# A change to a kernel

A Trainium2 kernel in Tile for eight cores. Each change is traced through the code before it is run; then its result is given, and at the end why.

## The inputs

From the reference program:

~~~python
kernel_name = 'mk_seq_postln_d1_jaxref_r8_c61703'
_drawn_inputs = setup_float32
def setup_float32(seed: int=0):
    np.random.seed(seed)
    _w = jnp.asarray
    def _L0_attn_setup():
        import jax, jax.numpy as jnp
        import numpy as np
        D_MODEL = 256
        N_HEADS = 16
        HEAD_DIM = D_MODEL // N_HEADS
        ROPE_THETA = 10000.0
        BATCH = 2
        SEQ_LEN = 256
        def _apply_rope(x):
            S = x.shape[2]
            inv_freq = 1.0 / ROPE_THETA ** (jnp.arange(0, HEAD_DIM, 2, dtype=jnp.float32) / HEAD_DIM)
            t = jnp.arange(S, dtype=jnp.float32)
            freqs = jnp.outer(t, inv_freq)
            cos = jnp.cos(freqs)
            sin = jnp.sin(freqs)
            x1 = x[..., 0::2]
            x2 = x[..., 1::2]
            rot = jnp.stack([x1 * cos - x2 * sin, x1 * sin + x2 * cos], axis=-1)
            return rot.reshape(x.shape)
        key = jax.random.key(0)
        ks = jax.random.split(key, 5)
        scale = 1.0 / np.sqrt(D_MODEL)
        x = jax.random.normal(ks[0], (BATCH, SEQ_LEN, D_MODEL), dtype=jnp.float32)
        Wq = jax.random.normal(ks[1], (D_MODEL, D_MODEL), dtype=jnp.float32) * scale
        Wk = jax.random.normal(ks[2], (D_MODEL, D_MODEL), dtype=jnp.float32) * scale
        Wv = jax.random.normal(ks[3], (D_MODEL, D_MODEL), dtype=jnp.float32) * scale
        Wo = jax.random.normal(ks[4], (D_MODEL, D_MODEL), dtype=jnp.float32) * scale
        return {'x': x, 'Wq': Wq, 'Wk': Wk, 'Wv': Wv, 'Wo': Wo}
    _L0_attn_in = _L0_attn_setup()
    def _L0_ffn_setup():
        import jax, jax.numpy as jnp
        import numpy as np
        def _sparsify_2to4(h):
            B, S, I = h.shape
            g = h.reshape(B, S, I // 4, 4)
            a = jnp.abs(g)
            _, idx = jax.lax.top_k(a, 2)
            pos = jnp.arange(4)
            mask = (pos == idx[..., 0:1]) | (pos == idx[..., 1:2])
            return (g * mask.astype(g.dtype)).reshape(B, S, I)
        key = jax.random.key(0)
        k1, k2, k3, k4 = jax.random.split(key, 4)
        B, S, H, I = (4, 256, 256, 1024)
        x = jax.random.normal(k1, (B, S, H), dtype=jnp.float32)
        w_gate = jax.random.normal(k2, (H, I), dtype=jnp.float32) / np.sqrt(H)
        w_up = jax.random.normal(k3, (H, I), dtype=jnp.float32) / np.sqrt(H)
        w_down = jax.random.normal(k4, (I, H), dtype=jnp.float32) / np.sqrt(I)
        return {'x': x, 'w_gate': w_gate, 'w_up': w_up, 'w_down': w_down}
    _L0_ffn_in = _L0_ffn_setup()
    _d = {'L0_attn_x': _L0_attn_in['x'], 'L0_attn_Wq': _L0_attn_in['Wq'], 'L0_attn_Wk': _L0_attn_in['Wk'], 'L0_attn_Wv': _L0_attn_in['Wv'], 'L0_attn_Wo': _L0_attn_in['Wo'], 'L0_ffn_w_gate': _L0_ffn_in['w_gate'], 'L0_ffn_w_up': _L0_ffn_in['w_up'], 'L0_ffn_w_down': _L0_ffn_in['w_down']}
    _x0 = _d['L0_attn_x']
    _d['L0_attn_x'] = jax.random.normal(jax.random.fold_in(jax.random.key(0), 1), (8, 512, 256), dtype=_x0.dtype)
    del _x0
    return _d
def setup_float32(seed=0):
    import zlib
    import numpy as np
    out = dict(_drawn_inputs(seed))
    spreads = {}
    factors = {}
    for name, (base, spread) in spreads.items():
        noise = np.random.default_rng([zlib.crc32(name.encode()), seed]).standard_normal(out[name].shape)
        drawn = base * np.exp(spread * noise) if base else spread * noise
        out[name] = jnp.asarray(drawn.astype(out[name].dtype))
    for name, factor in factors.items():
        out[name] = (out[name] * factor).astype(out[name].dtype)
    return out
def setup_inputs():
    return {k: jnp.asarray(v).astype(jnp.bfloat16) for k, v in setup_float32(0).items()}
~~~

## The kernel

This version passes the check below.

~~~python
import ml_dtypes
import numpy as np
import concourse.bass as bass
from concourse import mybir
from concourse.libnrt import CoreAddress, get_dma_mask_from_physical, logical_to_physical_core_id
BF = mybir.dt.bfloat16
F32 = mybir.dt.float32
ALU = mybir.AluOpType
ACT = mybir.ActivationFunctionType
S, D, NH, HD, I = 512, 256, 16, 16, 1024
NB = 4
def input_shard_spec():
    return {"L0_attn_x": (("core_a", "core_b", "hbm"), None, None)}
def _tables():
    inv = 1.0 / 10000.0 ** (np.arange(0, HD, 2, dtype=np.float64) / HD)
    ang = np.arange(S, dtype=np.float64)[None, :] * inv[:, None]
    cos = np.repeat(np.cos(ang), 2, axis=0)
    sin = np.repeat(np.sin(ang), 2, axis=0)
    rope = np.tile(np.concatenate([cos, sin], 0), (4, 1))
    d = np.zeros((32, 32))
    for j in range(8):
        e, o = 2 * j, 2 * j + 1
        ke = [(e, 1.0), (16 + o, -1.0)]
        ko = [(16 + e, 1.0), (o, 1.0)]
        for src, v in ke:
            d[src, e] += v
            d[src, 16 + o] -= v
        for src, v in ko:
            d[src, o] += v
            d[src, 16 + e] += v
    dd = np.zeros((128, 128))
    for h in range(4):
        dd[32 * h : 32 * h + 32, 32 * h : 32 * h + 32] = d
    return np.concatenate([np.eye(128), dd, rope], 1).astype(ml_dtypes.bfloat16)
def kernel(tc, ins, outs):
    nc = tc.nc
    x, out = ins["L0_attn_x"], outs[0]
    P = 128
    import contextlib
    with contextlib.ExitStack() as st:
        cst = st.enter_context(tc.sbuf_pool(name="cst", bufs=1))
        wk = st.enter_context(tc.sbuf_pool(name="wk", bufs=4))
        pp = st.enter_context(tc.sbuf_pool(name="pp", bufs=1))
        pS = st.enter_context(tc.psum_pool(name="pS", bufs=2))
        pG = st.enter_context(tc.psum_pool(name="pG", bufs=1))
        tab = nc.inline_tensor(_tables(), name="tabs")
        consts = cst.tile([P, 768], BF, name="consts")
        ident, dmat, rope = consts[:, 0:128], consts[:, 128:256], consts[:, 256:768]
        xs = cst.tile([P, NB, D], BF, name="xs")
        wq = cst.tile([P, 2, D], BF, name="wq")
        wkk = cst.tile([P, 2, D], BF, name="wkk")
        wv = cst.tile([P, 2, D], BF, name="wv")
        wo = cst.tile([P, 2, D], BF, name="wo")
        wg = cst.tile([P, 2, I], BF, name="wg")
        wu = cst.tile([P, 2, I], BF, name="wu")
        wd = cst.tile([P, 2, 4, D], BF, name="wd")
        def rows(nm):
            return ins["L0_" + nm][:, :].rearrange("(b p) d -> p b d", p=P)
        warm = cst.tile([P, S], BF, name="warm")
        nc.vector.memset(warm[:].bitcast(mybir.dt.uint32), 0)
        wps = pG.tile([P, S], F32, name="wps", tag="t")
        for k in range(9):
            nc.tensor.matmul(wps[:], warm[:, 0:P], warm[:], start=True, stop=True)
        nc.sync.dma_start(xs[:, 0], x[0, 0:P, :])
        nc.scalar.dma_start(consts[:, 0:256], tab[:, 0:256])
        nc.sync.dma_start(wkk[:], rows("attn_Wk"))
        nc.scalar.dma_start(wq[:], rows("attn_Wq"))
        nc.sync.dma_start(consts[:, 256:768], tab[:, 256:768])
        nc.sync.dma_start(wv[:], rows("attn_Wv"))
        nc.sync.dma_start(xs[:, 1:4], x[0, P:S, :].rearrange("(b p) d -> p b d", p=P))
        nc.sync.dma_start(wo[:], rows("attn_Wo"))
        nc.sync.dma_start(wg[:], rows("ffn_w_gate"))
        nc.sync.dma_start(wu[:], rows("ffn_w_up"))
        nc.sync.dma_start(wd[:], ins["L0_ffn_w_down"][:, :].rearrange("(a j r) h -> j a r h", j=P, r=4))
        vaug = cst.tile([P, NB, NH, HD + 1], BF, name="vaug")
        qm = cst.tile([P, 4, 4, S], BF, name="qm")
        U32 = mybir.dt.uint32
        nc.vector.memset(qm[:, :, :, 0:P].bitcast(U32), 0)
        nc.gpsimd.memset(qm[:, :, :, P:S].bitcast(U32), 0)
        nc.gpsimd.memset(vaug[:, :, :, HD : HD + 1], 1.0)
        kd = cst.tile([P, 4, S], BF, name="kd")
        mhalf = cst.tile([P, 1], F32, name="mhalf")
        nc.gpsimd.memset(mhalf[:], -0.5)
        xT = cst.tile([P, 2, S], BF, name="xT")
        wqT = cst.tile([P, 2, 2 * D], BF, name="wqT")
        wkT = cst.tile([P, 2, 2 * D], BF, name="wkT")
        wvT = cst.tile([P, 2, D], BF, name="wvT")
        woT = cst.tile([P, 2, D], BF, name="woT")
        def copy(eng, o, i):
            if eng is nc.scalar:
                eng.copy(o, i)
            else:
                eng.tensor_copy(o, i)
        def transpose_w(dst, src, blks, eng, tag="s"):
            n = len(blks)
            if tag == "s":
                ps = pS.tile([P, 2, 1024], BF, name="tps", tag="s")[:, :, 0 : n * P]
            else:
                ps = pG.tile([P, 2, 512], BF, name="tps", tag=tag)[:, :, 0 : n * P]
            for k, b in enumerate(blks):
                for ib in range(2):
                    nc.tensor.transpose(ps[:, ib, k * P : (k + 1) * P], src[:, b, ib * P : (ib + 1) * P], ident)
            if dst.shape[2] == 2 * n * P:
                for ib in range(2):
                    o4 = dst[:, ib].rearrange("p (h t r) -> p h t r", t=2, r=HD)
                    i4 = ps[:, ib].rearrange("p (h r) -> p h r", r=HD).unsqueeze(2).to_broadcast([P, NH, 2, HD])
                    copy(nc.scalar if ib else nc.vector, o4, i4)
            else:
                copy(eng, dst, ps)
        transpose_w(xT[:, :, 0:P], xs, [0], nc.vector)
        transpose_w(wkT, wkk, [0, 1], None)
        transpose_w(wqT, wq, [0, 1], None)
        ropeb = rope.rearrange("p (b q) -> p b q", b=NB)
        def proj0():
            sl = slice(0, P)
            rp = ropeb[:, 0:1, :].to_broadcast([P, 4, P])
            kps = pS.tile([P, 4, P], F32, name="kps", tag="s")
            for g in range(4):
                for ib in range(2):
                    nc.tensor.matmul(kps[:, g, :], wkT[:, ib, g * P : (g + 1) * P], xT[:, ib, sl], start=ib == 0, stop=ib == 1)
            kx = wk.tile([P, 4, P], BF, name="kx")
            nc.vector.tensor_mul(kx[:], kps[:], rp)
            qps = pS.tile([P, 4, P], F32, name="qps", tag="s")
            for g in range(4):
                for ib in range(2):
                    nc.tensor.matmul(qps[:, g, :], wqT[:, ib, g * P : (g + 1) * P], xT[:, ib, sl], start=ib == 0, stop=ib == 1)
            kps2 = pS.tile([P, 4, P], F32, name="kps2", tag="s")
            nc.tensor.matmul(kps2[:], dmat, kx[:], start=True, stop=True)
            nc.scalar.copy(kd[:, :, sl], kps2[:])
            qx = wk.tile([P, 4, P], BF, name="qx")
            nc.vector.tensor_mul(qx[:], qps[:], rp)
            for hl in range(4):
                r = slice(32 * hl, 32 * hl + 32)
                nc.vector.tensor_copy(qm[r, :, hl, sl], qx[r, :, :])
        R = S - P
        qxr = cst.tile([P, 4, R], BF, name="qxr")
        def proj_rest(g):
            kps = pG.tile([P, R], F32, name="kps", tag="g")
            for ib in range(2):
                nc.tensor.matmul(kps[:], wkT[:, ib, g * P : (g + 1) * P], xT[:, ib, P:S], start=ib == 0, stop=ib == 1)
            kx = wk.tile([P, R], BF, name="kxr")
            nc.vector.tensor_mul(kx[:], kps[:], rope[:, P:S])
            qps = pG.tile([P, R], F32, name="qps", tag="u")
            for ib in range(2):
                nc.tensor.matmul(qps[:], wqT[:, ib, g * P : (g + 1) * P], xT[:, ib, P:S], start=ib == 0, stop=ib == 1)
            kps2 = pG.tile([P, R], F32, name="kps2", tag="t")
            nc.tensor.matmul(kps2[:], dmat, kx[:], start=True, stop=True)
            nc.scalar.copy(kd[:, g, P:S], kps2[:])
            nc.vector.tensor_mul(qxr[:, g], qps[:], rope[:, P:S])
            if g % 2:
                gs = slice(g - 1, g + 1)
                for hl in range(4):
                    r = slice(32 * hl, 32 * hl + 32)
                    nc.sync.dma_start(qm[r, gs, hl, P:S], qxr[r, gs, :])
        def vproj(blk):
            sl = slice(blk * P, (blk + 1) * P)
            vps = pG.tile([P, D], F32, name="vps", tag="t")
            for ib in range(2):
                nc.tensor.matmul(vps[:], xT[:, ib, sl], wvT[:, ib, :], start=ib == 0, stop=ib == 1)
            nc.scalar.copy(vaug[:, blk, :, 0:HD], vps[:].rearrange("p (h r) -> p h r", h=NH))
        own = pp.tile([P, NB, D], BF, name="own")
        gat = pp.tile([P, NB, 8, D], BF, name="gat")
        def layernorm(ps, dst, tg, last=False):
            zb = wk.tile([P, D], BF, name="zb" + tg)
            stt = wk.tile([P, 6], F32, name="stt" + tg)
            mv = wk.tile([P, 2], F32, name="mv" + tg)
            rs = wk.tile([P, 1], F32, name="rs" + tg)
            ve = wk.tile([P, 1], F32, name="ve" + tg)
            nc.scalar.copy(zb[:], ps)
            nc.vector.bn_stats(stt[:], zb[:])
            nc.vector.bn_aggr(mv[:], stt[:])
            nc.vector.tensor_scalar_add(ve[:], mv[:, 1:2], 1e-5)
            nc.gpsimd.tensor_tensor(rs[:], ve[:], mhalf[:], ALU.pow)
            eng = nc.gpsimd if tg == "f" and not last else nc.vector
            eng.tensor_scalar(dst, zb[:], mv[:, 0:1], rs[:], ALU.subtract, ALU.mult)
        x1s, mids = {}, {}
        def attention(i):
            sl = slice(i * P, (i + 1) * P)
            pairs = [(g, kb) for g in range(4) for kb in range(i + 1)]
            twos = [pairs[n : n + 2] for n in range(0, len(pairs), 2)]
            lag = 2 if i == 0 else 1
            pts = {}
            def scores(two):
                sp = pS.tile([P, 2, 4, P], F32, name="sp", tag="s")
                for t, (g, kb) in enumerate(two):
                    nc.tensor.matmul(sp[:, t], kd[:, g, kb * P : (kb + 1) * P], qm[:, g, :, sl], start=True, stop=True)
                pt = wk.tile([P, 2, 4, P], BF, name="pt", bufs=12)
                nc.scalar.activation(pt[:], sp[:], ACT.Exp, scale=0.25)
                for t, (g, kb) in enumerate(two):
                    if kb == i:
                        nc.gpsimd.affine_select(
                            out=pt[:, t], in_=pt[:, t], pattern=[[0, 4], [1, P]], compare_op=ALU.is_ge,
                            fill=0.0, base=0, channel_multiplier=-1,
                        )
                    pts[g, kb] = pt[:, t]
            def pv(two):
                for g, kb in two:
                    if kb == i:
                        for hl in range(4):
                            h = 4 * g + hl
                            for k2 in range(i + 1):
                                nc.tensor.matmul(o[:, h], pts[g, k2][:, hl], vaug[:, k2, h], start=k2 == 0, stop=k2 == i)
            for n in range(len(twos) + lag):
                if n < len(twos):
                    scores(twos[n])
                    yield
                if n >= lag:
                    if n == lag:
                        o = pG.tile([P, NH, HD + 1], F32, name="o", tag="o")
                    pv(twos[n - lag])
                    yield
            rec = wk.tile([P, NH, 1], F32, name="rec")
            nc.vector.reciprocal(rec[:], o[:, :, HD : HD + 1])
            at = wk.tile([P, D], BF, name="at")
            nc.vector.tensor_mul(at[:].rearrange("p (h r) -> p h r", h=NH), o[:, :, 0:HD], rec[:].to_broadcast([P, NH, HD]))
            tp = pG.tile([P, 2, P], BF, name="tp", tag="o")
            for b in range(2):
                nc.tensor.transpose(tp[:, b], at[:, b * P : (b + 1) * P], ident)
            aT = wk.tile([P, 2, P], BF, name="aT")
            nc.vector.tensor_copy(aT[:], tp[:])
            z = pG.tile([P, D], F32, name="z", tag="o")
            for b in range(2):
                nc.tensor.matmul(z[:], aT[:, b], woT[:, b], start=b == 0, stop=False)
            for b in range(2):
                nc.tensor.matmul(z[:, b * P : (b + 1) * P], xT[:, b, sl], ident, start=False, stop=b == 1)
            x1 = wk.tile([P, D], BF, name="x1")
            layernorm(z[:], x1[:], "a")
            x1s[i] = x1
            yield
        def ffn(i):
            x1 = x1s[i]
            tp = pG.tile([P, 2, P], BF, name="tp2", tag="g")
            for b in range(2):
                nc.tensor.transpose(tp[:, b], x1[:, b * P : (b + 1) * P], ident)
            x1T = wk.tile([P, 2, P], BF, name="x1T")
            nc.scalar.copy(x1T[:], tp[:])
            yield
            h = wk.tile([P, 2, 4, P], BF, name="h")
            for jb in range(2):
                gps = pG.tile([P, 4, P], F32, name="gps", tag="g")
                ups = pG.tile([P, 4, P], F32, name="ups", tag="u")
                for ps, w in ((gps, wg), (ups, wu)):
                    for r in range(4):
                        for b in range(2):
                            lhs = w[:, b, jb * 512 + r : (jb + 1) * 512 : 4]
                            nc.tensor.matmul(ps[:, r], lhs, x1T[:, b], start=b == 0, stop=b == 1)
                th = wk.tile([P, 4, P], BF, name="th")
                nc.scalar.activation(th[:], gps[:], ACT.Tanh, scale=0.5)
                t1 = wk.tile([P, 4, P], BF, name="t1")
                nc.vector.scalar_tensor_tensor(t1[:], th[:], 1.0, gps[:], ALU.add, ALU.mult)
                nc.vector.scalar_tensor_tensor(h[:, jb], t1[:], 0.5, ups[:], ALU.mult, ALU.mult)
                yield
            a = wk.tile([P, 2, 4, P], BF, name="a")
            c = wk.tile([P, 2, 2, P], BF, name="c")
            mm = wk.tile([P, 2, 4, P], BF, name="mm")
            wl = wk.tile([P, 2, 4, P], BF, name="wl")
            dd = wk.tile([P, 2, 1, P], BF, name="dd")
            e = wk.tile([P, 2, 2, P], BF, name="e")
            kp = wk.tile([P, 2, 4, P], BF, name="kp")
            hk = wk.tile([P, 2, 4, P], BF, name="hk")
            U16 = mybir.dt.uint16
            V = nc.vector
            V.tensor_single_scalar(a[:].bitcast(U16), h[:].bitcast(U16), 0x7FFF, ALU.bitwise_and)
            ev, od = a[:, :, 0::2], a[:, :, 1::2]
            V.tensor_tensor(mm[:, :, 0::3], ev, od, ALU.max)
            V.tensor_tensor(mm[:, :, 1:3], ev, od, ALU.min)
            V.tensor_tensor(c[:], ev, od, ALU.is_ge)
            V.tensor_tensor(wl[:, :, 0:2], mm[:, :, 0:2], mm[:, :, 2:4], ALU.is_ge)
            V.tensor_scalar(wl[:, :, 2:4], wl[:, :, 0:2], -1.0, 1.0, ALU.mult, ALU.add)
            V.tensor_sub(dd[:], wl[:, :, 0:1], wl[:, :, 1:2])
            V.tensor_mul(e[:], c[:], dd[:].to_broadcast([P, 2, 2, P]))
            V.tensor_add(kp[:, :, 0::2], wl[:, :, 1:3], e[:])
            V.tensor_sub(kp[:, :, 1::2], wl[:, :, 0::3], e[:])
            for jb in range(2):
                V.tensor_mul(hk[:, jb], kp[:, jb], h[:, jb])
            mids[i] = x1T, hk
            yield
        def down(i):
            x1T, hk = mids[i]
            z = pG.tile([P, D], F32, name="z2", tag="t")
            for jb in range(2):
                for r in range(4):
                    nc.tensor.matmul(z[:], hk[:, jb, r], wd[:, jb, r], start=jb + r == 0, stop=False)
            for b in range(2):
                nc.tensor.matmul(z[:, b * P : (b + 1) * P], x1T[:, b], ident, start=False, stop=b == 1)
            layernorm(z[:], own[:, i], "f", i == NB - 1)
        def ship(n, blks):
            lo, hi = blks[0], blks[-1] + 1
            nc.sync.dma_start(out[0, lo * P : hi * P, :].rearrange("(b p) d -> p b d", p=P), own[:, lo:hi])
            recv = cc.sems[n]
            for arm in tc.SwitchCoreId([mybir.EngineType.Pool, mybir.EngineType.SP], n=128):
                rank = arm.logical % 8
                base = arm.logical - rank
                if rank:
                    peer = logical_to_physical_core_id(base, arm.node_id_4)
                    ca = CoreAddress.from_physical(peer)
                    mask = get_dma_mask_from_physical(arm.pa.phys, peer)
                    for b in blks:
                        cc.remote_dma(gat[:, b, rank], own[:, b], remote_sem=recv, pid=ca.pnc, routing_id=ca.rid, dma_engine_mask=mask)
                else:
                    if n == 0:
                        cc.wait_entry_barrier(synchronizes=[gat[:]])
                    inc = 0
                    for r in range(1, 8):
                        m = get_dma_mask_from_physical(logical_to_physical_core_id(base + r, arm.node_id_4), arm.pa.phys)
                        inc += bin(m).count("1") * len(blks)
                    cc.wait_inc(recv, inc, acquire=[gat[:, lo:hi]])
                    for b in blks:
                        nc.sync.dma_start(out[1:8, b * P : (b + 1) * P, :].rearrange("r p d -> p r d"), gat[:, b, 1:8])
        def go(gen, n=1):
            for _ in range(n):
                next(gen, None)
        A = [attention(i) for i in range(NB)]
        F = [ffn(i) for i in range(NB)]
        proj0()
        go(A[0], 2)
        transpose_w(wvT[:], wv, [0, 1], nc.vector, "t")
        vproj(0)
        transpose_w(xT[:, :, P:S], xs, [1, 2, 3], nc.vector, "g")
        with tc.collective(replica_groups=[list(range(8))], shared_outs=[gat[:]], sems=2) as cc:
            proj_rest(0)
            proj_rest(1)
            go(A[0], 2)
            transpose_w(woT[:], wo, [0, 1], nc.vector, "t")
            go(A[0], 9)
            proj_rest(2)
            proj_rest(3)
            for b in range(1, NB):
                vproj(b)
            for i in range(1, NB):
                n = 4 * (i + 1)
                go(F[i - 1], 1)
                go(A[i], 4)
                go(F[i - 1], 1)
                go(A[i], 2)
                go(F[i - 1], 1)
                go(A[i], 2)
                go(F[i - 1], 1)
                go(A[i], (n - 8) // 2)
                down(i - 1)
                go(A[i], 40)
            go(F[NB - 1], 9)
            ship(0, [0, 1, 2])
            down(NB - 1)
            ship(1, [3])
~~~

## The check

Each version is built for the chip and then run in the instruction-level simulator with its race detector on. The run must end, and the outputs must be finite and agree with the reference within bounds. A version can fail by a data race, a semaphore race, a deadlock, NaN or inf, wrong values, a read of memory that it has not written, or a refusal by the build. The simulator fills memory that was never written with NaN and refuses most reads of bytes that still belong to an earlier tile. Tile gives a tile its slot at its first write; tiles of one tag take their slots in the order in which the code first writes them, while other ready work may be reordered; a deadlock over slots is found when the kernel is built. The race detector takes semaphore waits and drains, with what follows from them, as order. Queue order serves between TensorE's matmuls and transposes, except in the row-tile case below; on another engine it does not order a compute instruction's write after an earlier compute instruction's read, whatever the distance. It also counts as data races, when nothing orders them, two engines on one PSUM bank and 32-partition quadrant, reads included; two matmuls from different row tiles of one tiling mode into one bank and quadrant; and two Pool instructions in which different Q7 cores both read or both write the same 16 partitions, the cores being counted from each operand's start partition. A wait on an engine's compute instruction covers its earlier compute instructions. Most reads of SBUF or PSUM bytes last written under another tensor's name are refused, padding included.

## Change 1, to the kernel above

~~~diff
--- before.py
+++ after.py
@@ -31,7 +31,7 @@
     dd = np.zeros((128, 128))
     for h in range(4):
         dd[32 * h : 32 * h + 32, 32 * h : 32 * h + 32] = d
-    return np.concatenate([np.eye(128), dd, rope], 1).astype(ml_dtypes.bfloat16)
+    return np.concatenate([np.eye(128), dd, np.triu(np.ones((128, 128))), rope], 1).astype(ml_dtypes.bfloat16)
 def kernel(tc, ins, outs):
     nc = tc.nc
     x, out = ins["L0_attn_x"], outs[0]
@@ -44,8 +44,8 @@
         pS = st.enter_context(tc.psum_pool(name="pS", bufs=2))
         pG = st.enter_context(tc.psum_pool(name="pG", bufs=1))
         tab = nc.inline_tensor(_tables(), name="tabs")
-        consts = cst.tile([P, 768], BF, name="consts")
-        ident, dmat, rope = consts[:, 0:128], consts[:, 128:256], consts[:, 256:768]
+        consts = cst.tile([P, 896], BF, name="consts")
+        ident, dmat, tri, rope = consts[:, 0:128], consts[:, 128:256], consts[:, 256:384], consts[:, 384:896]
         xs = cst.tile([P, NB, D], BF, name="xs")
         wq = cst.tile([P, 2, D], BF, name="wq")
         wkk = cst.tile([P, 2, D], BF, name="wkk")
@@ -59,13 +59,13 @@
         warm = cst.tile([P, S], BF, name="warm")
         nc.vector.memset(warm[:].bitcast(mybir.dt.uint32), 0)
         wps = pG.tile([P, S], F32, name="wps", tag="t")
-        for k in range(9):
+        for k in range(6):
             nc.tensor.matmul(wps[:], warm[:, 0:P], warm[:], start=True, stop=True)
         nc.sync.dma_start(xs[:, 0], x[0, 0:P, :])
         nc.scalar.dma_start(consts[:, 0:256], tab[:, 0:256])
         nc.sync.dma_start(wkk[:], rows("attn_Wk"))
         nc.scalar.dma_start(wq[:], rows("attn_Wq"))
-        nc.sync.dma_start(consts[:, 256:768], tab[:, 256:768])
+        nc.sync.dma_start(consts[:, 256:896], tab[:, 256:896])
         nc.sync.dma_start(wv[:], rows("attn_Wv"))
         nc.sync.dma_start(xs[:, 1:4], x[0, P:S, :].rearrange("(b p) d -> p b d", p=P))
         nc.sync.dma_start(wo[:], rows("attn_Wo"))
@@ -73,10 +73,9 @@
         nc.sync.dma_start(wu[:], rows("ffn_w_up"))
         nc.sync.dma_start(wd[:], ins["L0_ffn_w_down"][:, :].rearrange("(a j r) h -> j a r h", j=P, r=4))
         vaug = cst.tile([P, NB, NH, HD + 1], BF, name="vaug")
-        qm = cst.tile([P, 4, 4, S], BF, name="qm")
+        qm = cst.tile([P, 4, 4, S - P], BF, name="qm")
         U32 = mybir.dt.uint32
-        nc.vector.memset(qm[:, :, :, 0:P].bitcast(U32), 0)
-        nc.gpsimd.memset(qm[:, :, :, P:S].bitcast(U32), 0)
+        nc.gpsimd.memset(qm[:].bitcast(U32), 0)
         nc.gpsimd.memset(vaug[:, :, :, HD : HD + 1], 1.0)
         kd = cst.tile([P, 4, S], BF, name="kd")
         mhalf = cst.tile([P, 1], F32, name="mhalf")
@@ -104,12 +103,12 @@
                 for ib in range(2):
                     o4 = dst[:, ib].rearrange("p (h t r) -> p h t r", t=2, r=HD)
                     i4 = ps[:, ib].rearrange("p (h r) -> p h r", r=HD).unsqueeze(2).to_broadcast([P, NH, 2, HD])
-                    copy(nc.scalar if ib else nc.vector, o4, i4)
+                    copy(eng, o4, i4)
             else:
                 copy(eng, dst, ps)
-        transpose_w(xT[:, :, 0:P], xs, [0], nc.vector)
-        transpose_w(wkT, wkk, [0, 1], None)
-        transpose_w(wqT, wq, [0, 1], None)
+        transpose_w(xT[:, :, 0:P], xs, [0], nc.scalar, "g")
+        transpose_w(wkT, wkk, [0, 1], nc.vector)
+        transpose_w(wqT, wq, [0, 1], nc.scalar)
         ropeb = rope.rearrange("p (b q) -> p b q", b=NB)
         def proj0():
             sl = slice(0, P)
@@ -127,11 +126,9 @@
             kps2 = pS.tile([P, 4, P], F32, name="kps2", tag="s")
             nc.tensor.matmul(kps2[:], dmat, kx[:], start=True, stop=True)
             nc.scalar.copy(kd[:, :, sl], kps2[:])
-            qx = wk.tile([P, 4, P], BF, name="qx")
+            qx = cst.tile([P, 4, P], BF, name="qx")
             nc.vector.tensor_mul(qx[:], qps[:], rp)
-            for hl in range(4):
-                r = slice(32 * hl, 32 * hl + 32)
-                nc.vector.tensor_copy(qm[r, :, hl, sl], qx[r, :, :])
+            return qx
         R = S - P
         qxr = cst.tile([P, 4, R], BF, name="qxr")
         def proj_rest(g):
@@ -151,7 +148,7 @@
                 gs = slice(g - 1, g + 1)
                 for hl in range(4):
                     r = slice(32 * hl, 32 * hl + 32)
-                    nc.sync.dma_start(qm[r, gs, hl, P:S], qxr[r, gs, :])
+                    nc.sync.dma_start(qm[r, gs, hl], qxr[r, gs, :])
         def vproj(blk):
             sl = slice(blk * P, (blk + 1) * P)
             vps = pG.tile([P, D], F32, name="vps", tag="t")
@@ -183,11 +180,19 @@
             def scores(two):
                 sp = pS.tile([P, 2, 4, P], F32, name="sp", tag="s")
                 for t, (g, kb) in enumerate(two):
-                    nc.tensor.matmul(sp[:, t], kd[:, g, kb * P : (kb + 1) * P], qm[:, g, :, sl], start=True, stop=True)
+                    if i:
+                        qs = slice((i - 1) * P, i * P)
+                        nc.tensor.matmul(sp[:, t], kd[:, g, kb * P : (kb + 1) * P], qm[:, g, :, qs], start=True, stop=True)
+                    else:
+                        for hl in range(4):
+                            r = slice(32 * hl, 32 * hl + 32)
+                            nc.tensor.matmul(sp[:, t, hl], kd[r, g, 0:P], qx0[r, g], start=True, stop=True, tile_position=(32 * hl, 0))
                 pt = wk.tile([P, 2, 4, P], BF, name="pt", bufs=12)
                 nc.scalar.activation(pt[:], sp[:], ACT.Exp, scale=0.25)
                 for t, (g, kb) in enumerate(two):
-                    if kb == i:
+                    if i == 0 and t == 1:
+                        nc.vector.tensor_mul(pt[:, t], pt[:, t], tri.unsqueeze(1).to_broadcast([P, 4, P]))
+                    elif kb == i:
                         nc.gpsimd.affine_select(
                             out=pt[:, t], in_=pt[:, t], pattern=[[0, 4], [1, P]], compare_op=ALU.is_ge,
                             fill=0.0, base=0, channel_multiplier=-1,
@@ -217,7 +222,7 @@
             for b in range(2):
                 nc.tensor.transpose(tp[:, b], at[:, b * P : (b + 1) * P], ident)
             aT = wk.tile([P, 2, P], BF, name="aT")
-            nc.vector.tensor_copy(aT[:], tp[:])
+            copy(nc.scalar if i else nc.vector, aT[:], tp[:])
             z = pG.tile([P, D], F32, name="z", tag="o")
             for b in range(2):
                 nc.tensor.matmul(z[:], aT[:, b], woT[:, b], start=b == 0, stop=False)
@@ -246,9 +251,11 @@
                             nc.tensor.matmul(ps[:, r], lhs, x1T[:, b], start=b == 0, stop=b == 1)
                 th = wk.tile([P, 4, P], BF, name="th")
                 nc.scalar.activation(th[:], gps[:], ACT.Tanh, scale=0.5)
+                us = wk.tile([P, 4, P], BF, name="us")
+                nc.scalar.mul(us[:], ups[:], 0.5)
                 t1 = wk.tile([P, 4, P], BF, name="t1")
                 nc.vector.scalar_tensor_tensor(t1[:], th[:], 1.0, gps[:], ALU.add, ALU.mult)
-                nc.vector.scalar_tensor_tensor(h[:, jb], t1[:], 0.5, ups[:], ALU.mult, ALU.mult)
+                nc.vector.tensor_mul(h[:, jb], t1[:], us[:])
                 yield
             a = wk.tile([P, 2, 4, P], BF, name="a")
             c = wk.tile([P, 2, 2, P], BF, name="c")
@@ -312,7 +319,7 @@
                 next(gen, None)
         A = [attention(i) for i in range(NB)]
         F = [ffn(i) for i in range(NB)]
-        proj0()
+        qx0 = proj0()
         go(A[0], 2)
         transpose_w(wvT[:], wv, [0, 1], nc.vector, "t")
         vproj(0)
~~~

### Trace

1. The diff, in order.
- `_tables`: a 128-column upper triangle is inserted; the table grows to 896 columns.
- `consts`: `[P, 896]`; `tri` is 256:384, `rope` 384:896; the second DMA carries 256:896.
- Warm-up: nine matmuls on `wps` (tag `t`) become six.
- `qm`: 384 query columns instead of 512, with one Pool memset.
- `transpose_w`: the doubled copies use `eng`; the first `xT` transpose moves to tag `g` and ScalarE.
- `proj0`: the copies into `qm` go; `qx` lives in `cst` and is returned as `qx0`.
- `proj_rest`: the DMA target is `qm[r, gs, hl]`.
- `scores`: block 0 uses four 32-row matmuls with `tile_position`; other blocks shift the query slice by P; VectorE masks odd `t` of block 0.
- `aT`: ScalarE copies for i > 0.
- `ffn`: new `us` on ScalarE; `h` is a two-input product.

2. Table columns. `np.eye(128)`, `dd`, triangle and `rope` are 128 + 128 + 128 + 512 = 896. The DMAs 0:256 and 256:896 cover all of them under the name `consts`, before `tri` or `rope` is read. In `rope`, `ropeb` still splits 512 columns into four 128s. This closes.

3. Does the shorter warm-up leave something unwritten? `wps` has no reader, and each of the six matmuls has `start=True`. Only clock warmth can change.

4. `qm` coverage. The memset writes all 4 x 4 x 384 columns, 768 uint32 words per head group's 1536 columns, an even split. `proj_rest(1)` sends groups 0 and 1, `proj_rest(3)` groups 2 and 3, each `[32, 2, 384]` to `[32, 2, 384]`. For i = 1, `qs` is 0:128, original queries 128:256; for i = 2 it is 128:256; for i = 3 it is 256:384, the end of the tile. Off-diagonal partitions keep the zeros. Tile tracks memset before DMA before matmul, since all use the one tile. The indices hold.

5. `transpose_w` calls. For `xT[:, :, 0:P]`, `dst.shape[2]` is 128 and 2*n*P is 256, so the plain copy runs; the tag `g` tile is `[P, 2, 512]` bf16, 2 KiB, one bank. For `wkT` and `wqT`, 512 equals 2*2*128, so both `ib` copies take VectorE and ScalarE respectively; `eng` is no longer None. For `wvT`, 256 against 512 takes the plain branch. PSUM totals two slots of two banks for `s` plus four one-bank tags, eight banks. Nothing overflows.

6. Is `qx0` bound when `scores` first runs? `A` is built as generators, whose bodies wait for `go(A[0], 2)`; `qx0 = proj0()` stands above that. `qx` is written by the `tensor_mul` from `qps`, so its bytes exist under its own name. Inside the row slice, `kd[r, g, 0:P]` is `[32, 128]` and `qx0[r, g]` is `[32, 128]`, both starting at 32*hl. This matches `tile_position=(32 * hl, 0)`, and output partition 0 matches column 0. The operands are legal.

7. Arithmetic of the new scores. Before, `qm` held zeros outside head hl's 32 rows, so the 128-row contraction equalled the 32-row one. The new form gives the same number in principle. For the mask, partition is key and free index is query; `np.triu` keeps query >= key, as `affine_select` does with `channel_multiplier=-1`. The products with zero are finite. Both tensor inputs start at partition 0, so no quadrant mismatch arises.

8. Where do the four row-tiled matmuls write? `sp = pS.tile([P, 2, 4, P], F32, name="sp", tag="s")` is 2*4*128*4 = 4096 bytes per partition, two banks. `sp[:, t]` is 4*128*4 = 2048 bytes, exactly one bank. Block 0 has pairs (0,0), (1,0), (2,0), (3,0), hence two calls of `scores`. First call, t = 0, g = 0:
- hl = 0: row tile 0, bytes 0 to 511 of bank 0.
- hl = 1: row tile 32, bytes 512 to 1023 of bank 0.
- hl = 2: row tile 64, bytes 1024 to 1535.
- hl = 3: row tile 96, bytes 1536 to 2047.
All four cover partitions 0 to 127, that is all four quadrants. With t = 1 the same repeats in the tile's second bank for g = 1; the second call repeats it for g = 2 and 3.

9. Does anything order those four? They are adjacent TensorE instructions with no instruction on another engine between them, and their column ranges are disjoint, so no data dependence separates them. Tile gives two TensorE instructions queue order only, which is not enough across row tiles. The Trainium skill's PSUM page says different row tiles cannot access the same bank at the same time and that software must synchronize them; it measured two such writes into one bank and quadrant raising the collision error. The TensorE page describes matmuls in distinct row groups running concurrently, about 4 ns apart in start, while this output is 128 columns long. The check also counts two matmuls from different row tiles of one mode into one bank and quadrant. All four use the same 32-row by 128-column mode. The suspicion stands: hl = 0 and hl = 1 of the first `scores` collide.

10. Could `start=True` rescue this? It only clears written-bits; each matmul is its own group and overwrites its columns, so values would survive but the bank conflict stays.

11. Remaining hunks. `copy(nc.scalar if i else nc.vector, aT[:], tp[:])` reads PSUM and writes SBUF on legal engines, tracked by Tile. `us` is written by `nc.scalar.mul` from `ups` before `tensor_mul` reads it, and it has its own tag with four slots. ScalarE reading `ups` lets the `u` bank go after that copy; VectorE still reads `gps` in the `g` bank, a different bank. One bf16 rounding is added, and 0.5 is exact.

12. Weighing. The sums, indices, tags and writers hold, and the extra rounding is at most a mild value question. The row-tile writes into one bank are unconditional: they occur for every t of block 0, on every schedule, early in the run. The forecast is a data race reported at the first four score matmuls of block 0.

Verdict before the run: it fails with a data race (chance of passing: 4 in 100).

### Result

The version failed with a data race.

~~~text
concourse.bass_interp.WorkerRaceCondition: Worker process crashed during simulation: 1 (exit code 1), 2 (exit code 1), 3 (exit code 1), 4 (exit code 1), 5 (exit code 1), 6 (exit code 1), 7 (exit code 1), 8 (exit code 1)
Worker 1 raised bass_rust.PsumBankConflict: PSUM bank conflict (core 0): PE WRITE(sp_196) and the earlier PE WRITE(sp_196) both use PSUM bank 2, partitions 0-31, and nothing orders them: the earlier instruction is PE instruction #92 and engine PE is only synchronized with PE instructions through #86. PSUM collision: two Tensor Engine matmuls from different row tiles (stationary operands at SBUF partitions 0 and 32, tiling mode 32x128) write the same PSUM bank quadrant (partitions 0-127 and 0-127) without ordering. The PE array runs different row tiles of one tiling mode concurrently; on trn2 t [cut]
Prior Instruction I-197 :  PE Matmult wait:S[DVE_88]>=6 out=[dt.float32@sp_196_set:[[1024, 128], [1, 128]]] in=[dt.bfloat16@qx_194_set:[[512, 32], [1, 128]], dt.bfloat16@kd_142_set:[[2048, 32], [1, 128]]] start_tensor_calc=True stop_tensor_calc=True tile_size=(32, 128) tile_position=(0, 0) ldweights=False  layer=timed_kernel
Current Instruction I-198 :  PE Matmult out=[dt.float32@sp_196_set+128:[[1024, 128], [1, 128]]] in=[dt.bfloat16@qx_194_set+16384:[[512, 32], [1, 128]], dt.bfloat16@kd_142_set+65536:[[2048, 32], [1, 128]]] start_tensor_calc=True stop_tensor_calc=True tile_size=(32, 128) tile_position=(32, 0) ldweights=False  layer=timed_kernel
Prior Instruction Traceback:
File "kernel.py", line 323, in kernel
go(A[0], 2)
File "kernel.py", line 319, in go
next(gen, None)
File "kernel.py", line 210, in attention
scores(twos[n])
File "kernel.py", line 189, in scores
nc.tensor.matmul(sp[:, t
~~~

## Trying a fix

Steps 8 and 9 found this. `I-197` (`hl` 0) and `I-198` (`hl` 1, offset 128) write bank 2 from row tiles 0 and 32. The repair gives each row tile its own bank, holding one head row of all four groups; `pv` swaps its indices accordingly.

~~~diff
--- before.py
+++ after.py
@@ -185,7 +185,7 @@
                         nc.tensor.matmul(sp[:, t], kd[:, g, kb * P : (kb + 1) * P], qm[:, g, :, qs], start=True, stop=True)
                     else:
-                        for hl in range(4):
-                            r = slice(32 * hl, 32 * hl + 32)
-                            nc.tensor.matmul(sp[:, t, hl], kd[r, g, 0:P], qx0[r, g], start=True, stop=True, tile_position=(32 * hl, 0))
+                        r = slice(32 * g, 32 * g + 32)
+                        for k in range(4):
+                            nc.tensor.matmul(sp[:, t, k], kd[r, k, 0:P], qx0[r, k], start=True, stop=True, tile_position=(32 * g, 0))
                 pt = wk.tile([P, 2, 4, P], BF, name="pt", bufs=12)
                 nc.scalar.activation(pt[:], sp[:], ACT.Exp, scale=0.25)
@@ -205,5 +205,6 @@
                             h = 4 * g + hl
                             for k2 in range(i + 1):
-                                nc.tensor.matmul(o[:, h], pts[g, k2][:, hl], vaug[:, k2, h], start=k2 == 0, stop=k2 == i)
+                                pr = pts[g, k2][:, hl] if i else pts[hl, 0][:, g]
+                                nc.tensor.matmul(o[:, h], pr, vaug[:, k2, h], start=k2 == 0, stop=k2 == i)
             for n in range(len(twos) + lag):
                 if n < len(twos):
~~~

Each 2 KiB bank of block 0's `sp` now receives four 512-byte outputs from one row tile, and the two calls of `scores` use different slots. With `lag` 2 both calls precede `pv`, so all four `pts` entries exist. Tile counts and PSUM space stay the same, and both masks act on every query column alike. What remains is a fault hidden behind the first, or the bf16 rounding of `us`; both look unlikely. Chance of passing: 88 in 100.

The patched version passed the check.

The pass confirms that block 0's row tiles no longer conflict and that outputs hold, `us` rounding included; the patched version was not run on a chip. The patch cures the fault without an added wait and keeps the change. It gives up an overlap: `pv` of the first pair now needs `pt` from both calls of `scores`. No other printed line uses `tile_position`. The remaining hunks passed together, and none was tested alone.

## Why change 1 failed

Two TensorE writes from different row tiles of one tiling mode into one bank and quadrant need an order that queue order does not give. The rule is in the message and on the Trainium skill's PSUM page, which measured error 1004 for such writes at four or more columns; these have 128, so the same error is to be expected on a chip. Before the change one full-height matmul over zero-padded `qm` filled each bank of `sp`.

The trace in hindsight. Step 9 decided it, resting on step 8's layout. Step 10 says "values would survive"; that follows for the written-bits alone and is unsupported for the collision on a chip, since the Trainium skill's PSUM page reports error 1004 from four columns up and silently wrong sums at one or two. The extra bf16 rounding of `us`, left as a mild question in step 12, was not reached in the first run; the patched version ran with it and stayed within the bounds.

To carry over. When a full-height matmul is split into row tiles by `tile_position`, work out the PSUM bank and quadrants of each output, and check that different row tiles of one tiling mode never write the same bank and quadrant without a wait or an explicit drain that orders them.
